# A change to a kernel

A Trainium2 kernel in raw Bass. Each change is traced through the code before it is run; then its result is given, and at the end why.

## The inputs

From the reference program:

~~~python
kernel_name = 'mk_prb_d1_jaxref_r8_287ab4'
~~~

The reference program's inputs, by name, type and shape:

~~~text
L0_attn_x: float32 [1, 2048, 128]
L0_attn_Wqkv: float32 [384, 128]
L0_attn_Wout: float32 [128, 128]
L0_attn_bout: float32 [128]
L0_ffn_wqkv: float32 [2, 128, 1536]
L0_ffn_q_scale: float32 [2, 64]
L0_ffn_k_scale: float32 [2, 64]
L0_ffn_wo: float32 [2, 512, 128]
L0_ffn_ln_g: float32 [2, 128]
L0_ffn_ln_b: float32 [2, 128]
L0_ffn_w1: float32 [2, 128, 682]
L0_ffn_b1: float32 [2, 682]
L0_ffn_w2: float32 [2, 341, 128]
L0_ffn_b2: float32 [2, 128]
~~~

## The kernel

This version passes the check below. Parts that the changes do not touch are left out, as marked.

~~~python
from contextlib import ExitStack
import numpy as np
import concourse.bass as bass
import concourse.mybir as mybir
from concourse.alu_op_type import AluOpType as ALU
F32 = mybir.dt.float32
F32R = mybir.dt.float32r
BF16 = mybir.dt.bfloat16
ACT = mybir.ActivationFunctionType
AX = mybir.AxisListType
P = 128
N = 2048
DIM = 128
TILES = N // P
LAYERS = 2
HEADS, DH = 8, 64
HALF = DH // 2
INNER = HEADS * DH
WINDOW = 64
CHUNKS = INNER // P
QK_SCALE = 8.0
HID = int(DIM * 4 * 2 / 3)
HID_PARTS = [(0, 128), (128, 128), (256, HID - 256)]
LN_EPS = 1e-5
WIDE = 512
SPANS = N // WIDE
MASKED = -1e30
PATCH, SHIFT = 20, 2
BLOCK = PATCH * SHIFT
PATCH_BLOCKS = 13
PATCHED = PATCH_BLOCKS * BLOCK
A_HEADS, A_DH = 16, 8
A_SCALE = A_DH ** -0.5
A_STEP = 2 * BLOCK
A_STEPS = -(-PATCHED // A_STEP)
A_WIN = 112
W_PARTS = 2
W_PART = 3 * INNER // W_PARTS
QUADS = 4
LN_SHIFT = 2.0 ** 16
LN_UNSHIFT = float(np.log(2.0 ** 8))
NORM_FLOOR_SQ = 1e-24
def constants():
# ... lines 44 to 47 left out
    base = (half_idx.astype(np.float64) + 0.4 * DH) / (1.4 * DH)
    scale = base[None, :] ** ((t.astype(np.float64)[:, None] - N // 2) / (WINDOW // 2))
    cos, sin = np.cos(freqs), np.sin(freqs)
    def table(parts):
        full = np.stack([np.concatenate(x, 1) for x in parts], 1).astype(np.float32)
        return np.ascontiguousarray(full.reshape(TILES, P, 2, DH).transpose(1, 0, 2, 3))
    qs, ks = scale * QK_SCALE, 1.0 / scale
    cos_t = table([(cos * qs, cos * qs), (cos * ks, cos * ks)])
    sin_t = table([(sin * qs, -sin * qs), (sin * ks, -sin * ks)])
    ident = np.eye(P, dtype=np.float32)
    i = np.arange(P)[:, None] % WINDOW
    j = np.arange(2 * WINDOW)[None, :]
    usual = np.where((j >= i) & (j <= i + WINDOW), 0.0, MASKED)
    first = np.where((j >= WINDOW) & (j <= i + WINDOW), 0.0, MASKED)
    own = np.where(np.arange(P)[:, None] < WINDOW, first, usual)
    mask = np.stack([np.tile(usual, (1, 4)), np.tile(own, (1, 4))], 1)
    center = ident - 1.0 / P
# ... lines 65 to 71 left out
    masks = np.concatenate([ident, mask.reshape(P, -1)], 1).astype(np.float32)
    return {"cos_t": cos_t, "sin_t": sin_t, "small": small, "masks": masks}
def pack_vectors(ffn_b1, ffn_ln_g, ffn_ln_b, ffn_b2, attn_bout):
    b1 = np.zeros((LAYERS, 2, 3 * P), np.float32)
    b1[:, :, :HID] = np.reshape(ffn_b1, (LAYERS, 2, HID))
    rows = [b1.reshape(12, P), ffn_ln_g, ffn_ln_b, ffn_b2, np.reshape(attn_bout, (1, P))]
    return np.concatenate([np.asarray(r) for r in rows], 0).T
def after(eng, sem, count):
    if not isinstance(count, int) or count > 0:
        eng.wait_ge(sem, count)
def over_tiles(eng, step):
    for t in range(-1, TILES + 2):
        step(t, t % 2)
H_PARTS = [(slice(0, 64), 0), (slice(64, P), 1)]
def is_at(t, value):
    return isinstance(t, int) and t == value
def norm_span(t):
    first = TILES - 2
    return t - first if isinstance(t, int) and first <= t < first + SPANS - 1 else None
def there(t, count=TILES):
    return not isinstance(t, int) or 0 <= t < count
def over_patches(eng, step, in_front=lambda t: None):
    for t in range(-1, A_STEPS + 1):
        in_front(t)
        step(t, t % 2)
def early_tile(layer, j):
    return j - (SPANS - 2) if layer < LAYERS - 1 and isinstance(j, int) and j >= SPANS - 2 else None
def matmul3(pe, out, stationary, moving, start=True, stop=True):
    (s_hi, s_lo), (m_hi, m_lo) = stationary, moving
    pe.matmul(out, s_hi, m_hi, start=start, stop=False)
    pe.matmul(out, s_hi, m_lo, start=False, stop=False)
    return pe.matmul(out, s_lo, m_hi, start=False, stop=stop)
def cols(start, size):
    return slice(start, start + size) if isinstance(start, int) else bass.ds(start, size)
def build(nc, x, a_wqkv_t, a_wout_t, wqkv, q_scale, k_scale, wo, w1, w2, vectors_d,
          cos_d, sin_d, small_d, masks_d, out):
    ctx = ExitStack()
    with ctx:
        def sb(name, shape, dt=F32):
            return ctx.enter_context(nc.sbuf_tensor(name, shape, dt))
        def sem(name):
            return ctx.enter_context(nc.semaphore(name))
        small = sb("small", [P, 4 * P + 4])
        ident, center_w, mean_w = small[:, 0:P], small[:, P:2 * P], small[:, 2 * P:3 * P]
        value_mask, head_mask = small[:, 3 * P:4 * P], small[:, 4 * P:4 * P + 4]
        masks = sb("masks", [P, P + 2 * WIDE], BF16)
        ident_bf, usual_mask, first_mask = masks[:, 0:P], masks[:, P:P + WIDE], masks[:, P + WIDE:]
        cos_w = sb("cos_w", [P, TILES, 2, DH])
        sin_w = sb("sin_w", [P, TILES, 2, DH])
# ... lines 121 to 141 left out
        xin = sb("xin", [P, 1 + N])
        x1 = sb("x1", [P, N])
        masks_f = x1[:, 0:P + 2 * WIDE]
        x1_shift = sb("x1_shift", [P, 1 + N])
        x_patch = sb("x_patch", [P, N])
        hn_hi = sb("hn_hi", [P, N], F32R)
        hn_lo = sb("hn_lo", [P, N], F32R)
        hn = xn_tok[:].rearrange("p t d -> p (t d)")
        wqkv_raw = [x1_shift[:, 1:1 + 3 * INNER], w_raw[:]]
        w1_raw = hn[:, 0:2 * LAYERS * HID].rearrange("p (l n) -> p l n", l=LAYERS)
        h_hi = sb("h_hi", [P, 1 + N], F32R)
# ... lines 153 to 162 left out
        k_t = [sb(f"k_t{i}", [P, CHUNKS, WINDOW + P]) for i in range(2)]
# ... lines 164 to 173 left out
        def halves(tensor):
            return [tensor[:, 0:WIDE], tensor[:, WIDE:2 * WIDE]]
# ... lines 176 to 196 left out
        ps = ctx.enter_context(nc.psum_tensor("ps", [P, 8 * WIDE], F32))
        def bank(b, n=1):
            return ps[:, b * WIDE:(b + n) * WIDE]
# ... lines 200 to 266 left out
        sq_done = sem("sq_done")
        ss_done = sem("ss_done")
        lnss_done = sem("lnss_done")
        rnorm_done = sem("rnorm_done")
        rot_done = sem("rot_done")
        rot_summed = sem("rot_summed")
        rot_scaled = sem("rot_scaled")
        qkt_ready = sem("qkt_ready")
        qkt_evac = sem("qkt_evac")
        v_evac = sem("v_evac")
        v_off_in = sem("v_off_in")
        s_ready = sem("s_ready")
        max_done = sem("max_done")
        probs_done = sem("probs_done")
        inv_done = sem("inv_done")
        pt_ready = sem("pt_ready")
        pt_evac = [sem(f"pt_evac{g}") for g in range(2)]
        ot_ready = sem("ot_ready")
        o_scaled = sem("o_scaled")
        o_turned = sem("o_turned")
        ot_evac = sem("ot_evac")
        y_ready = sem("y_ready")
        x1_done = sem("x1_done")
        x1_shifted = sem("x1_shifted")
        cen_ready = sem("cen_ready")
        ln_sq_done = sem("ln_sq_done")
        var_ready = sem("var_ready")
        ln_log_done = sem("ln_log_done")
        ln_rstd_done = sem("ln_rstd_done")
        hn_scaled = sem("hn_scaled")
        hn_done = sem("hn_done")
        gate_ready = sem("gate_ready")
        lin_ready = sem("lin_ready")
# ... lines 300 to 308 left out
        def _(sp):
            for g in range(SPANS):
                sp.dma_start(x_raw[:, 4 * g:4 * g + 4, :],
                             x[0, g * WIDE:(g + 1) * WIDE, :].rearrange("(t p) d -> p t d", p=P)).then_inc(x_in[g], 16)
            sp.dma_start(masks_f, masks_d).then_inc(masks_in, 16)
            for layer in range(LAYERS):
                sp.dma_start(wqkv_raw[layer], wqkv[layer]).then_inc(wqkv_in[layer], 16)
            sp.dma_start(cos_w[:], cos_d).then_inc(tab_in, 16)
            sp.dma_start(sin_w[:], sin_d).then_inc(tab_in, 16)
            for part, scale in enumerate((q_scale, k_scale)):
                sp.dma_start(qk_scale[:, :, part, :], scale.partition_broadcast(P)).then_inc(tab_in, 16)
            sp.dma_start(wo_s[:], wo.rearrange("l (c p) n -> p l c n", p=P)).then_inc(w_in, 16)
            sp.dma_start(a_wout_s[:], a_wout_t).then_inc(fw_in, 16)
            for c, (at, size) in enumerate(HID_PARTS):
                sp.dma_start(w2_s[0:size, :, c, :],
                             w2[:, at:at + size, :].rearrange("l p n -> p l n")).then_inc(fw_in, 16)
            sp.dma_start(vectors[:], vectors_d).then_inc(fw_in, 16)
            sp.wait_ge(xn_tr, SPANS)
            sp.dma_start(w1_raw, w1.rearrange("l p n -> p l n")).then_inc(w1_in, 16)
            def shift_values(n, parity):
                after(sp, v_evac, n + 1)
                sp.dma_start(v_off[parity][0:WINDOW, :], v_tok[1 - parity][WINDOW:P, :]).then_inc(v_off_in, 16)
                sp.dma_start(v_off[parity][WINDOW:P, :], v_tok[parity][0:WINDOW, :]).then_inc(v_off_in, 16)
            sp.wait_ge(zeroed, 8)
            for layer in range(LAYERS):
                def step(t, parity):
                    if there(t):
                        shift_values(t + layer * TILES, parity)
                over_tiles(sp, step)
                if layer < LAYERS - 1:
                    sp.wait_ge(rot_done, 2 * TILES * (layer + 1))
                    sp.dma_start(cos_w[:], cos_d).then_inc(tab_in, 16)
                    sp.dma_start(sin_w[:], sin_d).then_inc(tab_in, 16)
            for j in range(SPANS):
                sp.wait_ge(out_done, j + 1)
                sp.dma_start(out[0, cols(j * WIDE, WIDE), :].rearrange("(q p) d -> p q d", p=P),
                             out_s[:].rearrange("p (q d) -> p q d", q=4)).then_inc(stored, 16)
            sp.wait_ge(stored, 16 * SPANS)
        @block.gpsimd
        def _(pool):
            pool.memset(xin[:, 0:1], 0.0).then_inc(zeroed, 1)
            pool.memset(x1_shift[:, 0:1], 0.0).then_inc(zeroed, 1)
            pool.memset(h_hi[:, 0:1].bitcast(F32), 0.0).then_inc(zeroed, 1)
            pool.memset(h_lo[:, 0:1].bitcast(F32), 0.0).then_inc(zeroed, 1)
            pool.memset(v_tok[1][:], 0.0).then_inc(zeroed, 1)
            pool.memset(k_t[0][:], 0.0).then_inc(zeroed, 1)
            pool.memset(eps_s[:, 0:1], LN_EPS).then_inc(zeroed, 1)
            pool.memset(eps_s[:, 1:2], LN_UNSHIFT).then_inc(zeroed, 1)
# ... lines 357 to 364 left out
            def split_wqkv(layer):
                pool.wait_ge(wqkv_rounded, W_PARTS * (layer + 1))
                pool.tensor_tensor(wqkv_lo[:, layer, :], wqkv_raw[layer], wqkv_hi[:, layer, :],
                                   ALU.subtract).then_inc(wqkv_split, 1)
# ... lines 369 to 372 left out
            pool.wait_ge(xin0_done, SPANS)
            def split_input(layer, g):
                jj = SPANS * layer + g
                pool.wait_ge(h_rounded, 2 * jj + 2)
                for rows, at in H_PARTS:
                    span = slice(at + g * WIDE, at + (g + 1) * WIDE)
                    pool.tensor_tensor(h_lo[rows, span], xin[rows, 1 + g * WIDE:1 + (g + 1) * WIDE], h_hi[rows, span],
                                       ALU.subtract).then_inc(h_split, 1)
            def sum_rotated(n):
                after(pool, x1_shifted, 2 * n - 6)
                after(pool, rot_done, 2 * n + 2)
                for part in range(2):
                    after(pool, qkt_ready, 2 * n + (part - 1))
                    span = slice(part * INNER, (part + 1) * INNER)
                    to, first, second = (b[:, span].rearrange("p (h s d) -> p h s d", h=HEADS, s=2)
                                         for b in (qkn, rot1, rot2))
                    pool.tensor_tensor(to, first, second[:, :, ::-1, :], ALU.add).then_inc(rot_summed, 1)
            def scale_rotated(n):
                after(pool, rnorm_done, n + 1)
                for part in range(2):
                    after(pool, rot_summed, 2 * n + (part + 1))
                    of = qkn[:, part * INNER:(part + 1) * INNER].rearrange("p (h d) -> p h d", d=DH)
                    pool.tensor_tensor(of, of, rnorm[:, part * HEADS:(part + 1) * HEADS].unsqueeze(2)
                                       .broadcast_to([P, HEADS, DH]), ALU.mult).then_inc(rot_scaled, 1)
            def shift_x1(n, t, ended):
                after(pool, rot_scaled, ended)
                after(pool, x1_done, n + 1)
                pool.tensor_copy(x1_shift[0:64, cols(t * P, P)], x1[0:64, cols(t * P, P)]).then_inc(x1_shifted, 1)
                pool.tensor_copy(x1_shift[64:P, cols(t * P + 1, P)], x1[64:P, cols(t * P, P)]).then_inc(x1_shifted, 1)
            for layer in range(LAYERS):
                n0 = layer * TILES
                def step(t, parity):
                    n = t + n0
                    if there(t + 1) and (layer == 0 or t >= 0):
                        sum_rotated(n + 1)
                        scale_rotated(n + 1)
                    if layer > 0 and t == 0:
                        pool.wait_ge(rot_scaled, 2 * n + 4)
                        split_input(layer, SPANS - 1)
                        pool.wait_ge(h_split, 2 * SPANS * (layer + 1))
                    if there(t - 2):
                        shift_x1(n - 2, t - 2, 2 * n + 4 if there(t + 1) else 2 * (n0 + TILES))
                if layer > 0:
                    pool.wait_ge(tables_done, 4 * (layer + 1))
                    for g in range(SPANS - 2):
                        split_input(layer, g)
                    pool.wait_ge(h_split, 2 * SPANS * (layer + 1) - 4)
                    sum_rotated(n0)
                    scale_rotated(n0)
                    pool.wait_ge(rot_scaled, 2 * n0 + 2)
                    split_input(layer, SPANS - 2)
                    pool.wait_ge(h_split, 2 * SPANS * (layer + 1) - 2)
# ... lines 425 to 432 left out
                        pool.tensor_tensor(w1_lo[:, other, :], w1_raw[:, other, :], w1_hi[:, other, :],
                                           ALU.subtract).then_inc(w1_split, 1)
                    split_wqkv(1)
                    pool.tensor_copy(x_patch[:, PATCHED:N], xin[:, 1 + PATCHED:1 + N]).then_inc(patch_rest_done, 1)
                    pool.wait_ge(w1_split, 2 * LAYERS)
                    pool.wait_ge(wqkv_split, LAYERS)
                    pool.wait_ge(patch_rest_done, 1)
                over_tiles(pool, step)
                if layer < LAYERS - 1:
                    pool.wait_ge(x1_shifted, 2 * (n0 + TILES))
        @block.tensor
        def _(pe):
            def turn_input(g):
                pe.wait_ge(xn_done, 4 * g + 4)
                if g != 2:
                    after(pe, xin0_done, min(g, 2))
                for q in range(4):
                    mm = pe.transpose(t0_ps[g][:, q * P:(q + 1) * P], xn_tok[:, 4 * g + q, :], ident)
                mm.then_inc(xn_tr, 1)
            def input_tile(n):
                at = n % TILES * P
                return h_hi[:, at:at + P], h_lo[:, at:at + P]
            def project_qk(layer, n):
                pe.wait_ge(h_split, 2 * (n // (TILES // SPANS)) + 2)
                after(pe, sq_done, n)
                for part in range(2):
                    span = slice(part * INNER, (part + 1) * INNER)
                    mm = matmul3(pe, qk_ps[:, span], input_tile(n),
                                 (wqkv_hi[:, layer, span], wqkv_lo[:, layer, span]))
                mm.then_inc(qk_ready, 1)
            def turn_patch_probs(t):
                after(pe, a_pn_done, t + 1)
                for g in range(QUADS):
                    mm = pe.transpose(a_tp[0:4 * PATCH, g * P:(g + 1) * P],
                                      a_pn[:, 4 * g:4 * g + 4, :].rearrange("p h k -> p (h k)"), ident)
                mm.then_inc(a_tp_done, 1)
            def patch_scores(t):
                for j in range(4):
                    at = BLOCK * (j // 2) + j % 2
                    for g in range(QUADS):
                        mm = pe.matmul(a_s[32 * j:32 * j + 32, g, :],
                                       a_q[32 * g:32 * g + 32, at:at + 63:SHIFT],
                                       a_k[32 * g:32 * g + 32, :, at:at + BLOCK - 1:SHIFT],
                                       start=True, stop=True)
                mm.then_inc(a_s_done, 1)
            def weigh_patch_values(t, parity):
                after(pe, a_pt_done, t + 1)
                after(pe, a_v_done, t + 1)
                after(pe, a_out_done, t)
                if is_at(t, 0):
                    pe.wait_ge(xin0_done, SPANS)
                for j in range(4):
                    for g in range(QUADS):
                        mm = pe.matmul(a_op[32 * j:32 * j + 32, 32 * g:32 * g + 32],
                                       a_pt[:, g * P + 32 * j:g * P + 32 * j + 32],
                                       a_v[parity][:, j, 32 * g:32 * g + 32], start=True, stop=True)
                mm.then_inc(a_op_done, 1)
            def project_patch_qk(t):
                after(pe, a_staged, 3 * t + 3)
                after(pe, a_k_done, t)
                pe.matmul(a_q_ps, a_wqkv_s[:, 0:DIM], a_x, start=True, stop=True)
                pe.matmul(a_k_ps, a_wqkv_s[:, DIM:2 * DIM], a_x,
                          start=True, stop=True).then_inc(a_qk_done, 1)
            def project_patch_values(t):
                after(pe, a_v_done, t)
                for j in range(4):
                    mm = pe.matmul(a_vr[0:4 * PATCH, j * DIM:(j + 1) * DIM],
                                   a_rep[:, j, :, :].rearrange("p r i -> p (r i)"),
                                   a_wqkv_s[:, 2 * DIM:3 * DIM], start=True, stop=True)
                mm.then_inc(a_vr_done, 1)
            def turn_patch_out(t):
                after(pe, a_o_done, t + 1)
                pe.transpose(a_op[:, P:2 * P], a_o[:], ident).then_inc(a_ot_done, 1)
            def patch_step(t, parity):
                if there(t, A_STEPS):
                    project_patch_values(t)
                if there(t - 2, A_STEPS):
                    turn_patch_out(t - 2)
                if is_at(t, 1):
                    pe.wait_ge(xin0_done, 3)
                if there(t, A_STEPS):
# ... lines 514 to 524 left out
            def in_front(t):
                if t == -1:
                    pe.wait_ge(const_in, 16)
                    turn_input(0)
                    pe.wait_ge(aw_in, 16)
                if t == 0:
                    turn_input(1)
                    turn_input(2)
                if t == 1:
                    turn_input(3)
                if t == A_STEPS:
                    pe.wait_ge(wqkv_split, 1)
                    pe.wait_ge(a_dif_done, A_STEPS)
                    project_qk(0, 0)
# ... lines 539 to 544 left out
            for layer in range(LAYERS):
                def project_v(n):
                    after(pe, v_evac, n)
                    span = slice(2 * INNER, 3 * INNER)
                    matmul3(pe, v_ps, input_tile(n),
                            (wqkv_hi[:, layer, span], wqkv_lo[:, layer, span])).then_inc(v_ready, 1)
                def turn(n, part, first):
                    after(pe, pt_evac[part], n if first else n - 1)
                    after(pe, rot_scaled, 2 * n + (part + 1))
                    for c in range(CHUNKS):
                        at = part * INNER + c * P
                        mm = pe.transpose(turn_ps[:, at:at + P], qkn[:, at:at + P], ident)
                    mm.then_inc(qkt_ready, 1)
                def scores(n, parity, mask):
                    after(pe, qkt_evac, 3 * n + 2)
                    for g in range(2):
                        after(pe, probs_done, 2 * n)
                        pe.matmul(s_ps[g], ident_bf, mask, start=True, stop=False, skip_group_check=True)
                    for c in range(CHUNKS):
                        for w in range(2):
                            for g in range(2):
                                rows = slice(64 * g, 64 * g + 64)
                                mm = pe.matmul(s_ps[g][w * WINDOW:(w + 1) * WINDOW, c * P:(c + 1) * P],
                                               q_t[rows, c, w * WINDOW:(w + 1) * WINDOW],
                                               k_t[parity][rows, c, w * WINDOW:w * WINDOW + P],
                                               start=False, stop=True, skip_group_check=True)
                                if c == CHUNKS - 1 and w == 1:
                                    mm.then_inc(s_ready, 1)
                def turn_probs(n, g, last):
                    after(pe, probs_done, 2 * n + (g + 1))
                    after(pe, pt_evac[g], n)
                    if not last:
                        after(pe, qkt_evac, 3 * n + (4 if g == 0 else 6))
                    for k in range(4):
                        mm = pe.transpose(turn_ps[:, (4 * g + k) * P:(4 * g + k + 1) * P], probs[:, 4 * g + k, :], ident)
                    mm.then_inc(pt_ready, 1)
                def weigh_values(n, parity):
                    after(pe, pt_evac[0], n + 1)
                    after(pe, pt_evac[1], n + 1)
                    after(pe, v_off_in, 32 * n + 32)
                    after(pe, x1_done, n)
                    for w in range(2):
                        v = (v_off if w == 0 else v_tok)[parity]
                        for k in range(HEADS):
                            head = (2 * (k % CHUNKS) + k // CHUNKS) * DH
                            mm = pe.matmul(ot_ps[w * WINDOW:(w + 1) * WINDOW, head:head + DH],
                                           probs_t[parity][:, k, w * WINDOW:(w + 1) * WINDOW],
                                           v[:, head:head + DH], start=True, stop=True)
                    mm.then_inc(ot_ready, 1)
                def turn_out_rows(n):
                    after(pe, o_scaled, n + 1)
                    for c in range(CHUNKS):
                        mm = pe.transpose(ot_ps[:, c * P:(c + 1) * P], o_tok[:, c * P:(c + 1) * P], ident)
                    mm.then_inc(o_turned, 1)
                def project_out(n):
                    after(pe, ot_evac, n + 1)
                    for c in range(CHUNKS):
                        mm = pe.matmul(y_ps[:, 0:P], wo_s[:, layer, c, :], o_t[:, c * P:(c + 1) * P],
                                       start=(c == 0), stop=(c == CHUNKS - 1))
                    mm.then_inc(y_ready, 1)
                def centered(j):
                    jj = SPANS * layer + j
                    last_tile = TILES * layer + 4 * j + 3
                    after(pe, x1_shifted, 2 * last_tile + 2)
                    after(pe, rot_done, 2 * TILES * (layer + 1))
                    after(pe, sq_done, TILES * (layer + 1))
                    if j > 0:
                        after(pe, v_evac, TILES * (layer + 1))
                    after(pe, hn_scaled, jj - 1)
                    pe.matmul(cen_ps[j % 2], center_w, x1_shift[:, j * WIDE:(j + 1) * WIDE],
                              start=True, stop=True).then_inc(cen_ready, 1)
                def variance(j):
                    jj = SPANS * layer + j
                    after(pe, ln_sq_done, jj + 1)
                    after(pe, ln_log_done, jj)
                    pe.matmul(var_ps, mean_w, ln_sq, start=True, stop=True).then_inc(var_ready, 1)
                def step(t, parity):
                    n = t + layer * TILES
                    j = norm_span(t)
                    if there(t):
                        mask = first_mask if isinstance(t, int) and t == 0 else usual_mask
                        scores(n, parity, mask)
                    if there(t - 2):
                        project_out(n - 2)
                    if j is not None:
                        centered(j)
                    if there(t + 2) and not is_at(t, -1):
                        project_qk(layer, n + 2)
                    if there(t - 1):
                        weigh_values(n - 1, 1 - parity)
                    if there(t + 1):
                        turn(n + 1, 0, t == -1)
                        project_v(n + 1)
                        turn(n + 1, 1, t == -1)
                    if there(t - 1):
                        turn_out_rows(n - 1)
                    if there(t):
                        turn_probs(n, 0, t == TILES - 1)
                        turn_probs(n, 1, t == TILES - 1)
                    if j is not None:
                        variance(j)
# ... lines 646 to 650 left out
                def turn_out(j):
                    after(pe, x2_done, SPANS * layer + j + 1)
                    after(pe, out_done, j)
                    for q in range(4):
                        mm = pe.transpose(tr_ps[:, q * P:(q + 1) * P], sum_t[:, q * P:(q + 1) * P], ident)
                    mm.then_inc(tr_ready, 1)
                def span(j):
# ... lines 658 to 660 left out
                    for c, (at, size) in enumerate(HID_PARTS):
                        after(pe, hh_done, 3 * jj if c < 2 else 3 * jj + 1)
                        gate, lin = slice(HID + at, HID + at + size), slice(at, at + size)
                        h = hn_hi[:, cols(j * WIDE, WIDE)], hn_lo[:, cols(j * WIDE, WIDE)]
# ... lines 665 to 692 left out
        def _(act):
# ... lines 694 to 697 left out
            def input_rstd(g):
                act.wait_ge(mv_done, 4 * g + 4)
                act.activation(ln0[:, 4 * g:4 * g + 4], mv[:, 4 * g:4 * g + 4, 1], ACT.Ln,
                               bias=eps_s[:, 0:1]).then_inc(ln0_done, 1)
                act.wait_ge(ln0_done, g + 1)
                act.activation(rstd0[:, 4 * g:4 * g + 4], ln0[:, 4 * g:4 * g + 4], ACT.Exp,
                               scale=-0.5).then_inc(rstd0_done, 1)
            def take_input(g):
                act.wait_ge(xn_tr, g + 1)
                act.copy(xin[:, 1 + g * WIDE:1 + (g + 1) * WIDE], t0_ps[g]).then_inc(xin0_done, 1)
            def round_input(layer, g):
                jj = SPANS * layer + g
                if layer == 0:
                    act.wait_ge(xin0_done, g + 1)
                else:
                    act.wait_ge(x2_done, SPANS * (layer - 1) + g + 1)
                for rows, at in H_PARTS:
                    act.copy(h_hi[rows, at + g * WIDE:at + (g + 1) * WIDE],
                             xin[rows, 1 + g * WIDE:1 + (g + 1) * WIDE]).then_inc(h_rounded, 1)
            def round_part(layer, at):
                act.copy(wqkv_hi[:, layer, cols(at, W_PART)],
                         wqkv_raw[layer][:, cols(at, W_PART)]).then_inc(wqkv_rounded, 1)
            def patch_step(t, parity):
                if there(t - 1, A_STEPS):
                    after(act, a_tp_done, t)
                    after(act, a_op_done, t - 1)
                    act.copy(a_pt, a_tp[0:4 * PATCH, :]).then_inc(a_pt_done, 1)
                if there(t, A_STEPS):
                    after(act, a_dif_done, t + 1)
# ... lines 727 to 742 left out
            def norms(n):
                after(act, qk_ready, n + 1)
                after(act, rot_done, 2 * n + 2)
                after(act, ss_done, 2 * n)
                act.activation(sq[:], qk_ps, ACT.Square).then_inc(sq_done, 1)
            def inverse_norms(n):
                after(act, ss_done, 2 * n + 2)
                act.activation(lnss[:], ssc[:], ACT.Ln, scale=LN_SHIFT).then_inc(lnss_done, 1)
                after(act, lnss_done, n + 1)
                after(act, rot_scaled, 2 * n)
                act.activation(rnorm[:], lnss[:], ACT.Exp, scale=-0.5, bias=eps_s[:, 1:2]).then_inc(rnorm_done, 1)
            def in_front(t):
                if t == -1:
                    act.wait_ge(const_in, 16)
                    input_rstd(0)
                    take_input(0)
                    input_rstd(1)
                if t == 0:
                    input_rstd(2)
                    input_rstd(3)
                    take_input(1)
                    take_input(2)
                if t == 1:
                    take_input(3)
                    act.wait_ge(wqkv_in[1], 16)
                if t == A_STEPS:
                    norms(0)
# ... lines 770 to 772 left out
            for layer in range(LAYERS):
                def take_v(n, parity):
                    after(act, v_ready, n + 1)
                    after(act, v_off_in, 32 * n)
                    act.copy(v_tok[parity][:], v_ps).then_inc(v_evac, 1)
                def take_q(n):
                    after(act, qkt_ready, 2 * n + 1)
                    act.copy(q_t[:], turn_ps[:, 0:INNER].rearrange("p (c q) -> p c q", c=CHUNKS)).then_inc(qkt_evac, 1)
                k_new = turn_ps[:, INNER:].rearrange("p (c k) -> p c k", c=CHUNKS)
                def take_k(n, parity):
                    after(act, qkt_ready, 2 * n + 2)
                    act.copy(k_t[parity][:, :, WINDOW:], k_new).then_inc(qkt_evac, 1)
                def pass_k_on(parity, layers_last):
                    if layers_last:
                        act.memzero(k_t[1 - parity][:, :, 0:WINDOW]).then_inc(qkt_evac, 1)
                    else:
                        act.copy(k_t[1 - parity][:, :, 0:WINDOW], k_new[:, :, WINDOW:]).then_inc(qkt_evac, 1)
                def exps(n, g):
                    after(act, max_done, 2 * n + (g + 1))
                    after(act, pt_ready, 2 * n + (g - 1))
                    after(act, inv_done, n)
                    for cw in range(4):
                        k = 4 * g + cw
                        e = act.activation(probs[:, k, :], s_ps[g][:, cw * P:(cw + 1) * P], ACT.Exp,
                                           bias=neg_max[:, k:k + 1], accum_out=row_sum[:, k:k + 1])
                    e.then_inc(probs_done, 1)
                def take_probs(n, parity):
                    after(act, pt_ready, 2 * n + 2)
                    after(act, ot_ready, n - 1)
                    act.copy(probs_t[parity][:, 4:8, :],
                             turn_ps[:, INNER:].rearrange("p (c k) -> p c k", c=4)).then_inc(pt_evac[1], 1)
                def take_o(n):
                    after(act, o_turned, n + 1)
                    after(act, y_ready, n)
                    act.copy(o_t[:], ot_ps).then_inc(ot_evac, 1)
                def square(j):
                    jj = SPANS * layer + j
                    after(act, cen_ready, jj + 1)
                    after(act, ss_done, 2 * TILES * (layer + 1))
                    after(act, var_ready, jj)
                    act.activation(ln_sq, cen_ps[j % 2], ACT.Square).then_inc(ln_sq_done, 1)
                def norm_rstd(j):
                    jj = SPANS * layer + j
                    after(act, var_ready, jj + 1)
                    act.activation(ln_log, var_ps, ACT.Ln, bias=eps_s[:, 0:1]).then_inc(ln_log_done, 1)
                    after(act, ln_log_done, jj + 1)
                    after(act, rot_summed, 2 * TILES * (layer + 1))
                    after(act, hn_scaled, jj - 1)
                    act.activation(ln_rstd[j % 2], ln_log, ACT.Exp, scale=-0.5).then_inc(ln_rstd_done, 1)
                def step(t, parity):
                    n = t + layer * TILES
                    j = norm_span(t)
                    if there(t):
                        exps(n, 0)
                        exps(n, 1)
                    if j is not None:
                        square(j)
                    if there(t + 1):
                        take_q(n + 1)
                        take_k(n + 1, 1 - parity)
                        pass_k_on(1 - parity, is_at(t, TILES - 2))
                    if there(t + 2) and not is_at(t, -1):
                        norms(n + 2)
                    if there(t - 1):
                        take_o(n - 1)
                    if there(t):
                        take_probs(n, parity)
                    if j is not None:
                        norm_rstd(j)
                    if there(t + 1):
                        take_v(n + 1, 1 - parity)
                    if there(t + 2):
                        inverse_norms(n + 2)
                    if layer > 0 and t == -1:
                        round_input(layer, SPANS - 1)
                over_tiles(act, step)
# ... lines 849 to 851 left out
                def span(j):
                    jj = j + SPANS * layer
                    early = early_tile(layer, j)
                    for c, (at, size) in enumerate(HID_PARTS):
                        after(act, gate_ready, 3 * jj + (c + 1))
                        after(act, hh_done, 3 * jj if c < 2 else 3 * jj + 1)
                        act.activation(gelu_s[c % 2][0:size, :], gate_ps[c % 2][0:size, :], ACT.Gelu,
                                       bias=b1_s[0:size, layer, 1, c:c + 1]).then_inc(gelu_done, 1)
                        if layer < LAYERS - 1 and j > 0 and c == 0:
                            round_input(layer + 1, j - 1)
                        if is_at(j, 1) and c == 0:
                            square(SPANS - 1)
                    if early is not None:
                        norms(TILES * (layer + 1) + early)
                    if early is not None or is_at(j, 1):
                        act.preload_act_table_set("natural_log_exp_and_others")
                        if is_at(j, 1):
                            norm_rstd(SPANS - 1)
                        elif early == 0:
# ... lines 871 to 876 left out
        def _(dve):
            def input_stats(g):
                dve.wait_ge(x_in[g], 16)
                for t in range(4 * g, 4 * g + 4):
                    dve.bn_stats(stats[:, t, :], x_raw[:, t, :]).then_inc(stat_done, 1)
                for t in range(4 * g, 4 * g + 4):
                    dve.wait_ge(stat_done, t + 1)
                    dve.bn_aggr(mv[:, t, :], stats[:, t, :]).then_inc(mv_done, 1)
            def stage_patches(t):
                after(dve, a_vr_done, t)
                dve.tensor_copy(a_x, xin[:, cols(t * A_STEP + 1, A_WIN)]).then_inc(a_staged, 1)
                after(dve, a_staged, 3 * t + 1)
                for s in range(SHIFT):
                    of = a_x[:, 0:A_STEP].rearrange("p (b i s) -> p b i s", b=2, s=SHIFT)[:, :, :, s]
                    dve.tensor_copy(a_rep.rearrange("p (b s) r i -> p b s r i", s=SHIFT)[:, :, s],
                                    of.unsqueeze(2).broadcast_to([P, 2, 4, PATCH])).then_inc(a_staged, 1)
            def patch_values(t, parity):
                after(dve, a_vr_done, t + 1)
                after(dve, a_op_done, t - 1)
                dve.tensor_tensor(a_v[parity], a_vr[0:4 * PATCH, :].rearrange("p (j d) -> p j d", j=4),
                                  value_mask[0:4 * PATCH, :].unsqueeze(1).broadcast_to([4 * PATCH, 4, DIM]),
                                  ALU.mult).then_inc(a_v_done, 1)
            def patch_differences(t):
                s4 = a_s.rearrange("p g (h k) -> p g h k", h=4)
                after(dve, a_s_done, t + 1)
                dve.tensor_reduce(a_max[:], s4, AX.X, ALU.max).then_inc(a_max_done, 1)
                after(dve, a_max_done, t + 1)
                after(dve, a_p_done, t)
                dve.tensor_tensor(a_dif[:].rearrange("p (g h) k -> p g h k", g=4), s4,
                                  a_max[:].rearrange("p (g h) -> p g h", g=4).unsqueeze(3)
                                  .broadcast_to([P, 4, 4, PATCH]), ALU.subtract).then_inc(a_dif_done, 1)
            def put_patches(t):
                after(dve, a_ot_done, t + 1)
                blocks = PATCH_BLOCKS - 2 * (A_STEPS - 1) if is_at(t, A_STEPS - 1) else 2
                for s in range(SHIFT):
                    to = x_patch[:, cols(t * A_STEP, A_STEP)].rearrange("p (b i s) -> p b i s", b=2, s=SHIFT)
                    of = a_op[:, P:2 * P].rearrange("p (b s i) -> p b s i", b=2, s=SHIFT)
                    o = dve.tensor_copy(to[:, 0:blocks, :, s], of[:, 0:blocks, s, 0:PATCH])
                o.then_inc(a_out_done, 1)
# ... lines 916 to 935 left out
            def sum_squares(n):
                after(dve, sq_done, n + 1)
                dve.reduce_sum(ss[:], sq[:].rearrange("p (h d) -> p h d", d=DH), AX.X).then_inc(ss_done, 1)
                after(dve, ss_done, 2 * n + 1)
                after(dve, lnss_done, n)
                dve.tensor_scalar(ssc[:], ss[:], NORM_FLOOR_SQ, None, ALU.max).then_inc(ss_done, 1)
            def rotate(n, t, table):
                to = rot1 if table is cos_w else rot2
                after(dve, qk_ready, n + 1)
                after(dve, rot_summed, 2 * n)
                dve.tensor_tensor(to[:].rearrange("p (a h d) -> p a h d", a=2, d=DH),
                                  qk_ps.rearrange("p (a h d) -> p a h d", a=2, d=DH),
                                  table[:, t, :, :].unsqueeze(2).broadcast_to([P, 2, HEADS, DH]),
                                  ALU.mult).then_inc(rot_done, 1)
            def scale_table(layer, table, part):
                after(dve, tab_in, 64 + 32 * layer)
                dve.tensor_tensor(table[:, :, part, :], table[:, :, part, :],
                                  qk_scale[:, layer, part, :].unsqueeze(1).broadcast_to([P, TILES, DH]),
                                  ALU.mult).then_inc(tables_done, 1)
            def normalize_input(g):
                dve.wait_ge(rstd0_done, g + 1)
                for t in range(4 * g, 4 * g + 4):
                    dve.tensor_scalar(xn_tok[:, t, :], x_raw[:, t, :], mv[:, t, 0:1], rstd0[:, t:t + 1],
                                      ALU.subtract, ALU.mult).then_inc(xn_done, 1)
            def in_front(t):
                if t == -1:
                    input_stats(0)
                    normalize_input(0)
                    input_stats(1)
                    dve.wait_ge(const_in, 16)
                    dve.wait_ge(xin0_done, 1)
                if t == 0:
                    normalize_input(1)
                    input_stats(2)
                    input_stats(3)
                    normalize_input(2)
                    normalize_input(3)
                if t == 1:
                    dve.wait_ge(xin0_done, 2)
                if t == A_STEPS:
                    dve.wait_ge(tables_done, 4)
                    rotate(0, 0, cos_w)
                    rotate(0, 0, sin_w)
                    sum_squares(0)
# ... lines 980 to 984 left out
            for layer in range(LAYERS):
                def maxima(n, g):
                    after(dve, s_ready, 2 * n + (g + 1))
                    dve.tensor_reduce(neg_max[:, 4 * g:4 * g + 4], s_ps[g].rearrange("p (c k) -> p c k", c=4),
                                      AX.X, ALU.max, negate=True).then_inc(max_done, 1)
                def invert(n):
                    after(dve, probs_done, 2 * n + 2)
                    dve.reciprocal(row_inv[:], row_sum[:]).then_inc(inv_done, 1)
                def scale_out(n):
                    after(dve, ot_ready, n + 1)
                    after(dve, inv_done, n + 1)
                    after(dve, o_turned, n)
                    o = ot_ps.rearrange("p (c h d) -> p c h d", c=CHUNKS, h=2)
                    inv = row_inv[:].rearrange("p (h c) -> p c h", h=2)
                    dve.tensor_tensor(o_tok[:].rearrange("p (c h d) -> p c h d", c=CHUNKS, h=2), o,
                                      inv.unsqueeze(3).broadcast_to([P, CHUNKS, 2, DH]), ALU.mult).then_inc(o_scaled, 1)
                def take_probs(n, parity):
                    after(dve, pt_ready, 2 * n + 1)
                    after(dve, ot_ready, n - 1)
                    dve.tensor_copy(probs_t[parity][:, 0:4, :],
                                    turn_ps[:, 0:INNER].rearrange("p (c k) -> p c k", c=4)).then_inc(pt_evac[0], 1)
                def residual(n, t):
                    after(dve, y_ready, n + 1)
                    dve.tensor_tensor(x1[:, cols(t * P, P)], y_ps[:, 0:P], xin[:, cols(t * P + 1, P)],
                                      ALU.add).then_inc(x1_done, 1)
                def normalize(j):
                    jj = SPANS * layer + j
                    span = slice(j * WIDE, (j + 1) * WIDE)
                    after(dve, ln_rstd_done, jj + 1)
                    dve.tensor_tensor(hn[:, span], cen_ps[j % 2], ln_rstd[j % 2], ALU.mult).then_inc(hn_scaled, 1)
                    after(dve, hn_scaled, jj + 1)
                    dve.tensor_scalar(hn[:, span], hn[:, span], vec_s[:, layer:layer + 1],
                                      vec_s[:, 2 + layer:3 + layer], ALU.mult, ALU.add).then_inc(hn_done, 1)
                def split_normalized(j):
                    jj = SPANS * layer + j
                    span = slice(j * WIDE, (j + 1) * WIDE)
                    after(dve, hn_done, jj + 1)
                    dve.tensor_copy(hn_hi[:, span], hn[:, span]).then_inc(hn_split, 1)
                    after(dve, hn_split, 2 * jj + 1)
                    dve.tensor_tensor(hn_lo[:, span], hn[:, span], hn_hi[:, span], ALU.subtract).then_inc(hn_split, 1)
                def step(t, parity):
                    n = t + layer * TILES
                    if there(t):
                        maxima(n, 0)
                    if there(t - 2):
                        residual(n - 2, t - 2)
                    if there(t):
                        maxima(n, 1)
                    if there(t + 2) and t >= 0:
                        rotate(n + 2, t + 2, cos_w)
                    if there(t - 1):
                        scale_out(n - 1)
                    if there(t + 2) and t >= 0:
                        rotate(n + 2, t + 2, sin_w)
                    if there(t):
                        take_probs(n, parity)
                    if there(t + 2) and not is_at(t, -1):
                        sum_squares(n + 2)
                    if there(t):
                        invert(n)
                    if norm_span(t - 1) is not None:
                        normalize(norm_span(t - 1))
                        split_normalized(norm_span(t - 1))
# ... lines 1048 to 1053 left out
                def put_out(j):
                    after(dve, tr_ready, j + 1)
                    after(dve, stored, 16 * j)
                    dve.tensor_tensor(out_s[:], tr_ps,
                                      x_raw[:].rearrange("p t d -> p (t d)")[:, cols(j * WIDE, WIDE)],
                                      ALU.add).then_inc(out_done, 1)
# ... lines 1060 to 1097 left out
def kernel(**inputs):
# ... lines 1099 to 1116 left out
    for name, a in named.items():
        a = np.ascontiguousarray(a)
        arrays[f"in_{name}"] = a
        args.append(nc.dram_tensor(f"in_{name}", a.shape, mybir.dt.from_np(a.dtype), kind="ExternalInput").ap())
    out = nc.dram_tensor("out", (1, N, DIM), F32, kind="ExternalOutput").ap()
# ... lines 1122 to 1125 left out
~~~

## The check

Each version is built for the chip and then run in the instruction-level simulator with its race detector on. The run must end, and the outputs must be finite and agree with the reference within bounds. A version can fail by a data race, a semaphore race, a deadlock, NaN or inf, wrong values, a read of memory that it has not written, or a refusal by the build. The simulator fills memory that was never written with NaN and refuses most reads of bytes that still belong to an earlier tile.

## Change 1, to the kernel above

~~~diff
--- before.py
+++ after.py
@@ -94,6 +94,10 @@
     for t in range(-1, A_STEPS + 1):
         in_front(t)
         step(t, t % 2)
+def copied(n):
+    return 2 * n + n // TILES
+def passed(n):
+    return n // 2 + 1 - (n // TILES if n % 2 else 0)
 def early_tile(layer, j):
     return j - (SPANS - 2) if layer < LAYERS - 1 and isinstance(j, int) and j >= SPANS - 2 else None
 def matmul3(pe, out, stationary, moving, start=True, stop=True):
@@ -273,6 +277,7 @@
         rot_scaled = sem("rot_scaled")
         qkt_ready = sem("qkt_ready")
         qkt_evac = sem("qkt_evac")
+        k_passed = [sem(f"k_passed{i}") for i in range(2)]
         v_evac = sem("v_evac")
         v_off_in = sem("v_off_in")
         s_ready = sem("s_ready")
@@ -287,7 +292,7 @@
         ot_evac = sem("ot_evac")
         y_ready = sem("y_ready")
         x1_done = sem("x1_done")
-        x1_shifted = sem("x1_shifted")
+        x1_shifted = [sem(f"x1_shifted{j}") for j in range(SPANS)]
         cen_ready = sem("cen_ready")
         ln_sq_done = sem("ln_sq_done")
         var_ready = sem("var_ready")
@@ -329,11 +334,24 @@
                 after(sp, v_evac, n + 1)
                 sp.dma_start(v_off[parity][0:WINDOW, :], v_tok[1 - parity][WINDOW:P, :]).then_inc(v_off_in, 16)
                 sp.dma_start(v_off[parity][WINDOW:P, :], v_tok[parity][0:WINDOW, :]).then_inc(v_off_in, 16)
+            def pass_k_on(n, parity):
+                sp.wait_ge(qkt_evac, copied(n) + 2)
+                after(sp, s_ready, 2 * n)
+                sp.dma_start(k_t[1 - parity][:, :, 0:WINDOW], k_t[parity][:, :, P:P + WINDOW]).then_inc(k_passed[parity], 16)
+            def shift_x1(n, t):
+                sp.wait_ge(x1_done, n + 1)
+                sp.dma_start(x1_shift[0:64, cols(t * P, P)], x1[0:64, cols(t * P, P)]).then_inc(x1_shifted[t * P // WIDE], 16)
+                sp.dma_start(x1_shift[64:P, cols(t * P + 1, P)], x1[64:P, cols(t * P, P)]).then_inc(x1_shifted[t * P // WIDE], 16)
             sp.wait_ge(zeroed, 8)
             for layer in range(LAYERS):
                 def step(t, parity):
+                    n = t + layer * TILES
+                    if there(t) and t < TILES - 1:
+                        pass_k_on(n, parity)
                     if there(t):
-                        shift_values(t + layer * TILES, parity)
+                        shift_values(n, parity)
+                    if there(t - 2):
+                        shift_x1(n - 2, t - 2)
                 over_tiles(sp, step)
                 if layer < LAYERS - 1:
                     sp.wait_ge(rot_done, 2 * TILES * (layer + 1))
@@ -379,7 +397,6 @@
                     pool.tensor_tensor(h_lo[rows, span], xin[rows, 1 + g * WIDE:1 + (g + 1) * WIDE], h_hi[rows, span],
                                        ALU.subtract).then_inc(h_split, 1)
             def sum_rotated(n):
-                after(pool, x1_shifted, 2 * n - 6)
                 after(pool, rot_done, 2 * n + 2)
                 for part in range(2):
                     after(pool, qkt_ready, 2 * n + (part - 1))
@@ -394,11 +411,6 @@
                     of = qkn[:, part * INNER:(part + 1) * INNER].rearrange("p (h d) -> p h d", d=DH)
                     pool.tensor_tensor(of, of, rnorm[:, part * HEADS:(part + 1) * HEADS].unsqueeze(2)
                                        .broadcast_to([P, HEADS, DH]), ALU.mult).then_inc(rot_scaled, 1)
-            def shift_x1(n, t, ended):
-                after(pool, rot_scaled, ended)
-                after(pool, x1_done, n + 1)
-                pool.tensor_copy(x1_shift[0:64, cols(t * P, P)], x1[0:64, cols(t * P, P)]).then_inc(x1_shifted, 1)
-                pool.tensor_copy(x1_shift[64:P, cols(t * P + 1, P)], x1[64:P, cols(t * P, P)]).then_inc(x1_shifted, 1)
             for layer in range(LAYERS):
                 n0 = layer * TILES
                 def step(t, parity):
@@ -410,8 +422,6 @@
                         pool.wait_ge(rot_scaled, 2 * n + 4)
                         split_input(layer, SPANS - 1)
                         pool.wait_ge(h_split, 2 * SPANS * (layer + 1))
-                    if there(t - 2):
-                        shift_x1(n - 2, t - 2, 2 * n + 4 if there(t + 1) else 2 * (n0 + TILES))
                 if layer > 0:
                     pool.wait_ge(tables_done, 4 * (layer + 1))
                     for g in range(SPANS - 2):
@@ -439,7 +449,7 @@
                     pool.wait_ge(patch_rest_done, 1)
                 over_tiles(pool, step)
                 if layer < LAYERS - 1:
-                    pool.wait_ge(x1_shifted, 2 * (n0 + TILES))
+                    pool.wait_ge(rot_scaled, 2 * (n0 + TILES))
         @block.tensor
         def _(pe):
             def turn_input(g):
@@ -556,7 +566,9 @@
                         mm = pe.transpose(turn_ps[:, at:at + P], qkn[:, at:at + P], ident)
                     mm.then_inc(qkt_ready, 1)
                 def scores(n, parity, mask):
-                    after(pe, qkt_evac, 3 * n + 2)
+                    after(pe, qkt_evac, copied(n) + 2)
+                    if n % TILES > 0:
+                        after(pe, k_passed[(n - 1) % 2], 16 * passed(n - 1))
                     for g in range(2):
                         after(pe, probs_done, 2 * n)
                         pe.matmul(s_ps[g], ident_bf, mask, start=True, stop=False, skip_group_check=True)
@@ -574,7 +586,7 @@
                     after(pe, probs_done, 2 * n + (g + 1))
                     after(pe, pt_evac[g], n)
                     if not last:
-                        after(pe, qkt_evac, 3 * n + (4 if g == 0 else 6))
+                        after(pe, qkt_evac, copied(n + 1) + g + 1)
                     for k in range(4):
                         mm = pe.transpose(turn_ps[:, (4 * g + k) * P:(4 * g + k + 1) * P], probs[:, 4 * g + k, :], ident)
                     mm.then_inc(pt_ready, 1)
@@ -604,8 +616,7 @@
                     mm.then_inc(y_ready, 1)
                 def centered(j):
                     jj = SPANS * layer + j
-                    last_tile = TILES * layer + 4 * j + 3
-                    after(pe, x1_shifted, 2 * last_tile + 2)
+                    after(pe, x1_shifted[j], 32 * (TILES // SPANS) * (layer + 1))
                     after(pe, rot_done, 2 * TILES * (layer + 1))
                     after(pe, sq_done, TILES * (layer + 1))
                     if j > 0:
@@ -782,11 +793,8 @@
                 def take_k(n, parity):
                     after(act, qkt_ready, 2 * n + 2)
                     act.copy(k_t[parity][:, :, WINDOW:], k_new).then_inc(qkt_evac, 1)
-                def pass_k_on(parity, layers_last):
-                    if layers_last:
-                        act.memzero(k_t[1 - parity][:, :, 0:WINDOW]).then_inc(qkt_evac, 1)
-                    else:
-                        act.copy(k_t[1 - parity][:, :, 0:WINDOW], k_new[:, :, WINDOW:]).then_inc(qkt_evac, 1)
+                def clear_passed(parity):
+                    act.memzero(k_t[1 - parity][:, :, 0:WINDOW]).then_inc(qkt_evac, 1)
                 def exps(n, g):
                     after(act, max_done, 2 * n + (g + 1))
                     after(act, pt_ready, 2 * n + (g - 1))
@@ -830,7 +838,8 @@
                     if there(t + 1):
                         take_q(n + 1)
                         take_k(n + 1, 1 - parity)
-                        pass_k_on(1 - parity, is_at(t, TILES - 2))
+                        if is_at(t, TILES - 2):
+                            clear_passed(1 - parity)
                     if there(t + 2) and not is_at(t, -1):
                         norms(n + 2)
                     if there(t - 1):
~~~

### Trace

1. Hunks in order.
   - New helpers `copied(n)` and `passed(n)`.
   - New semaphores `k_passed[0..1]`; `x1_shifted` becomes a list of four.
   - SP gains `pass_k_on` (DMA within `k_t`) and `shift_x1` (two DMAs `x1` to `x1_shift`), called in its step.
   - Pool loses its `x1_shifted` wait in `sum_rotated`, its `shift_x1` and the call; its layer-end wait becomes `rot_scaled`.
   - PE `scores`, `turn_probs` and `centered` get new waits.
   - ACT loses the per-tile `pass_k_on`; `clear_passed` stays for `t == 14`.

2. Counts on `qkt_evac`. ACT adds one in `take_q`, one in `take_k`, and one in `clear_passed` after tile 15 (and 31).
   - After tile 0: 2 = `copied(0)+2`.
   - After tile 15's `take_k`: 32 = `copied(15)+2`; after the clear, 33.
   - After tile 16: 35, and `copied(16)+2` = 32+1+2 = 35.
   - After tile 31's `take_k`: 65 = 62+1+2.

   Every wait names the intended instruction, and tile 16's wait also covers the clear.

3. Counts on `k_passed`. SP calls `pass_k_on` for t = 0..14, indexed by `parity` = n % 2.
   - Even tiles give 8 per layer: `passed(0)` = 1, `passed(14)` = 8, `passed(16)` = 9, `passed(30)` = 16.
   - Odd tiles give 7, as 15 is skipped: `passed(1)` = 1, `passed(13)` = 7, `passed(17)` = 8+1-1 = 8, `passed(29)` = 14.

   All agree with the DMAs issued. `scores(16)` skips the wait through `n % TILES > 0`, and no pass is issued for tile 15.

4. Could a later DMA on the same semaphore fill the count early, as the Trainium skill's DMA page warns for DMAs sharing one? The DMA for n+2 waits `qkt_evac` for `take_k(n+2)`. That follows `qkt_ready` from `turn(n+2, 1)`, which PE issues in step n+1 after `scores(n+1)` waited for `k_passed[n % 2]`. Only one DMA per semaphore is in flight. Across the layer boundary, 14 then 16 and 13 then 17 are ordered alike.

5. Bytes of the pass. The old copy took `k_new[:, :, WINDOW:]`, the tile's columns 64..127. `take_k` places the tile at 64..191 of `k_t[parity]`, so these are 128..191, the new source `P:P + WINDOW`. Destination 0..63 of the other buffer is disjoint from that buffer's `take_k` range.
   - Read after write: `sp.wait_ge(qkt_evac, copied(n) + 2)`.
   - Write after read: the destination was read by `scores(n-1)`; `after(sp, s_ready, 2 * n)` needs both increments of every earlier tile.
   - Source overwritten by `take_k(n+2)`: closed by the chain of step 4.
   - First trip: `k_t[1][:, :, 0:64]` is never memset, but tile 1 reads it only after pass 0 lands. `k_t[0]` is zeroed and SP waits `zeroed` 8.

6. `clear_passed` at t = 14 has parity 0 and is called with 1, so it zeroes `k_t[0][:, :, 0:64]`. Might pass 13, which writes the same bytes, or `scores(14)`, which reads them, still be running? ACT has just run `exps(14, ...)`, which follows `max_done`, then `s_ready` of `scores(14)`, which itself waited for `k_passed[1]` at 7*16. Both are finished. Pass 14 reads `k_t[0]` columns 128..191 and writes `k_t[1]`, so it does not overlap. `take_k(16)` into `k_t[0]` comes after `scores(15)`, which waited for pass 14.

7. `turn_ps`. `turn_probs(n, g)` waits `copied(n+1)+1` or `+2`, which are `take_q(n+1)` and `take_k(n+1)`. The old `3n+6` also covered the third reader of `turn_ps`; that reader now reads `k_t`, so no reader of the bank is left uncovered. For n = 14 the values are 31 and 32; for n = 15 `last` skips the wait, and no later turn has filled the bank.

8. `shift_x1` on SP. `sp.wait_ge(x1_done, n + 1)` orders it after `residual(n)`. Four tiles per span, two DMAs each, 16 per DMA: 128 per layer, equal to `32 * (TILES // SPANS) * (layer + 1)`. The wait takes the whole total, so mixed completions do not matter. Layer 1's DMAs on `x1_shifted[j]` follow layer 1's `x1_done`, well after PE's layer 0 `centered(j)`.

9. Does `centered(j)` cover every byte it reads? Rows 64..127 are written one column to the right, so tile 3 writes column 512, which belongs to span 1 while its increment goes to `x1_shifted[0]`. `centered(1)` waits only on `x1_shifted[1]`. However, `centered(0)` ran earlier on PE (t = 14, then 15 and 16) and waited for `x1_shifted[0]` in the same layer. The column is ordered by PE's own queue. The call for span 3 is in the partly omitted `span`; ACT's `square(SPANS - 1)` at j = 1 places it after the first three.

10. Other owners of these buffers. `x1_shift[:, 1:1537]` is `wqkv_raw[0]`, read by ACT's rounding and by Pool's `split_wqkv(0)`. Pool's own `pool.wait_ge(wqkv_split, LAYERS)` ahead of its tile loop used to keep the shift behind that read. Now `x1_done` follows `y_ready`, which follows PE's `pe.wait_ge(wqkv_split, 1)` before `project_qk(0, 0)`. Column 0 is memset under `zeroed`, which SP awaits. `x1` is rewritten for the same tile by layer 1's `residual`, after `y_ready` from PE, behind all layer 0 `centered` waits. Any FFN reuse of `x1` or `x1_shift` in omitted lines cannot be judged.

11. Pool's removed waits. `x1_shifted, 2n-6` only held full-partition work behind the half-partition shifts, which are gone. The GPSIMD page of the Trainium skill warns that Pool instructions are no barrier between its cores. The remaining kind changes keep their waits, among them `rot_scaled, 2n+4` before `split_input`, `h_split` after it, and now `rot_scaled` 32 at the layer end (tiles 0..15, two each). `qkn` reuse is still held by `qkt_ready, 2n + (part - 1)`, and `h_lo` by `h_rounded`, itself behind `x2_done`.

12. Deadlock? SP step n runs pass n, values n, shift n-2.
   - Pass n needs ACT step n-1 and `scores(n-1)`.
   - Shift n-2 needs `residual(n-2)`, hence `project_out(n-2)` in PE step n right after `scores(n)`, which needs pass n-1 from SP step n-1.
   - `take_v(n+1)` on ACT needs `shift_values(n)`, which stands before the shift in SP step n.
   - `weigh_values(n-1)` needs SP step n-1 only.

   At t = 16 and 17 only shifts 14 and 15 remain. `centered(2)` at t = 16 needs tiles 8..11, issued by SP step 13. The table reload now stands behind shift 15, which needs only DVE step 17. No edge points forward.

13. Legality. The new DMAs are plain F32 SBUF to SBUF on SP, with partitions on dim 0: 128 rows of four 64-element runs, and 64 rows starting at 0 or 64. The last shift ends at column 2048, inside `1 + N`. Five semaphores are added.

14. Weighing. No fault follows from the printed lines. The riskiest new access is the DMA into `k_t[1 - parity][:, :, 0:WINDOW]`, closed by `after(sp, s_ready, 2 * n)` on one side and the `k_passed` wait in `scores` on the other. The remaining doubt lies in the omitted FFN lines. The forecast is that the version passes.

Verdict before the run: it passes the check (chance of passing: 88 in 100).

### Result

The version passed the check. It also gave the right result on a Trainium2 chip.

## Why change 1 passed

A near version failed with a semaphore race:

~~~text
SemaphoreRace: SP (I-79) increments semaphore 161:k_passed from 16 to 32 and is not ordered after PE (I-1241)'s wait for it >= 16, which can be met by SP (I-73) (incremented it to 16) and also by this update: on hardware the wait may pass after either.
~~~

From that version to this one (the hunks that bear on the fault; 2 others are left out):

~~~diff
--- before.py
+++ after.py
@@ -97,4 +97,6 @@
 def copied(n):
     return 2 * n + n // TILES
+def passed(n):
+    return n // 2 + 1 - (n // TILES if n % 2 else 0)
 def early_tile(layer, j):
     return j - (SPANS - 2) if layer < LAYERS - 1 and isinstance(j, int) and j >= SPANS - 2 else None
@@ -276,5 +278,5 @@
         qkt_ready = sem("qkt_ready")
         qkt_evac = sem("qkt_evac")
-        k_passed = sem("k_passed")
+        k_passed = [sem(f"k_passed{i}") for i in range(2)]
         v_evac = sem("v_evac")
         v_off_in = sem("v_off_in")
@@ -336,9 +338,9 @@
                 sp.wait_ge(qkt_evac, copied(n) + 2)
                 after(sp, s_ready, 2 * n)
-                sp.dma_start(k_t[1 - parity][:, :, 0:WINDOW], k_t[parity][:, :, P:P + WINDOW]).then_inc(k_passed, 16)
+                sp.dma_start(k_t[1 - parity][:, :, 0:WINDOW], k_t[parity][:, :, P:P + WINDOW]).then_inc(k_passed[parity], 16)
             def shift_x1(n, t):
                 sp.wait_ge(x1_done, n + 1)
-                sp.dma_start(x1_shift[0:64, cols(t * P, P)], x1[0:64, cols(t * P, P)]).then_inc(x1_shifted, 16)
-                sp.dma_start(x1_shift[64:P, cols(t * P + 1, P)], x1[64:P, cols(t * P, P)]).then_inc(x1_shifted, 16)
+                sp.dma_start(x1_shift[0:64, cols(t * P, P)], x1[0:64, cols(t * P, P)]).then_inc(x1_shifted[t * P // WIDE], 16)
+                sp.dma_start(x1_shift[64:P, cols(t * P + 1, P)], x1[64:P, cols(t * P, P)]).then_inc(x1_shifted[t * P // WIDE], 16)
             sp.wait_ge(zeroed, 8)
             for layer in range(LAYERS):
@@ -566,5 +568,6 @@
                 def scores(n, parity, mask):
                     after(pe, qkt_evac, copied(n) + 2)
-                    after(pe, k_passed, 16 * (n - n // TILES))
+                    if n % TILES > 0:
+                        after(pe, k_passed[(n - 1) % 2], 16 * passed(n - 1))
                     for g in range(2):
                         after(pe, probs_done, 2 * n)
~~~

It could most easily have broken at the wait in `scores` for the passed keys. In the near version every pass added 16 to one `k_passed`. `scores(1)` waited for 16*(1-0) = 16, meaning pass 0.

Pass 1 waits for `qkt_evac` at `copied(1) + 2` = 4 and for `s_ready` at 2, which is `scores(0)`. Neither follows PE's wait in `scores(1)` or pass 0's own increment, so passes 0 and 1 can be in flight together. The message says the same: I-79 raises the semaphore from 16 to 32 unordered after I-1241's wait, which I-73 meets. Only the first two passes raise the semaphore to 16 and then to 32, so these are pass 0 and pass 1. The Trainium skill's DMA page gives the chip's reason: a DMA's 16 arrives in parts, so two DMAs in flight on one semaphore can reach 16 before the first has landed. No chip run of the near version is shown.

Here `.then_inc(k_passed[parity], 16)` puts neighbouring passes on different semaphores. The next pass on the same one, n+2 (or 17 after 13, whose larger count covers the same wait), stands behind `after(sp, s_ready, 2 * n)`, with 2(n+2) meaning both increments of `scores(n+1)`. That comes after its wait for pass n. `passed` counts 8 even and 7 odd passes per layer, so each wait equals the total issued.

The split of `x1_shifted` per span likely closes a like exposure in `centered`, whose wait in the near version is not printed; the message names only `k_passed`.

The trace in hindsight. The forecast was right. Step 4 decided it: it asked whether a later DMA on the same semaphore could fill the count early, and closed that by the chain from pass n+2 back to the wait in `scores(n+1)`. Steps 3 and 8 supply the counts, which recount correctly: 8 and 7 passes per layer, 4*2*16 = 128 per span.

Step 9, on span 3's call, rested on the partly omitted `span`; step 10 left FFN reuse of `x1` and `x1_shift` open. The simulator pass finds no race there, and the chip run gave the right result.

To carry over. When a copy on a compute engine becomes a DMA whose semaphore is waited on per item, check that the next DMA on that semaphore is issued only after the wait for the previous one has passed or after the previous one's full increment; otherwise its partial increments can meet that wait.
